# A change to a kernel

A Trainium2 kernel in Tile for eight cores. Each change is traced through the code before it is run; then its result is given, and at the end why.

## The inputs

From the reference program:

~~~python
kernel_name = 'mk_xattn_ffn_d1_seqx_r4_ca4cc9'
~~~

The reference program's inputs, by name, type and shape, before any split over the cores:

~~~text
x: bfloat16 [2, 512, 256]
ctx_1024: bfloat16 [2, 1024, 256]
L0_xattn_W_Q: bfloat16 [256, 256]
L0_xattn_b_Q: bfloat16 [256]
L0_xattn_W_K: bfloat16 [256, 256]
L0_xattn_b_K: bfloat16 [256]
L0_xattn_W_V: bfloat16 [256, 256]
L0_xattn_b_V: bfloat16 [256]
L0_xattn_W_O: bfloat16 [256, 256]
L0_xattn_b_O: bfloat16 [256]
L0_ffn_router_w: bfloat16 [8, 256]
L0_ffn_router_bias: bfloat16 [8]
L0_ffn_sw1: bfloat16 [256, 512]
L0_ffn_sw3: bfloat16 [256, 512]
L0_ffn_sw2: bfloat16 [512, 256]
L0_ffn_ew1: bfloat16 [8, 256, 256]
L0_ffn_ew2: bfloat16 [8, 256, 256]
~~~

## The kernel

This version passes the check below. Lines that stand in the diff are not repeated here, as marked.

~~~python
import numpy as np
from concourse import bass, mybir
from concourse.libnrt import PhysicalAddress, get_dma_mask_from_physical, logical_to_physical_core_id
BF = mybir.dt.bfloat16
FH = mybir.dt.float16
F32 = mybir.dt.float32
I32 = mybir.dt.int32
ACT = mybir.ActivationFunctionType
ALU = mybir.AluOpType
# ... lines 10 to 15 stand in the diff
D = 256
FK = 2 * D
FV = 2 * H * DV
GROUPS = [list(range(8))]
BOUND_SQ = (4.0 * 60.0) ** 2
def input_shard_spec():
    return {
        "x": ("core_a", ("core_b", "hbm"), None),
        "ctx_1024": ("core_a", ("core_b", "hbm"), None),
    }
def arm_phys(arm, r):
    base = arm.logical - arm.logical % 8
    phys = logical_to_physical_core_id(base + r, arm.node_id_4)
    return PhysicalAddress.from_phys(phys, node_id=arm.node_id_4)
def kernel(tc, ins, outs):
    nc = tc.nc
    out = outs[0]
    x = ins["x"][0]
    ctx = ins["ctx_1024"][0]
    W = {k: ins["L0_xattn_W_" + k] for k in "QKVO"}
    bias = {k: ins["L0_xattn_b_" + k] for k in "QKVO"}
    rw, rb = ins["L0_ffn_router_w"], ins["L0_ffn_router_bias"]
    sw1, sw3, sw2 = ins["L0_ffn_sw1"], ins["L0_ffn_sw3"], ins["L0_ffn_sw2"]
    ew1, ew2 = ins["L0_ffn_ew1"], ins["L0_ffn_ew2"]
    with (
        tc.sbuf_pool(name="sb", bufs=1) as sb,
        tc.sbuf_pool(name="wk", bufs=2) as wk,
        tc.psum_pool(name="pss", bufs=2) as pss,
        tc.psum_pool(name="psw", bufs=3) as psw,
        tc.psum_pool(name="psa", bufs=1) as psa,
    ):
        gath = [sb.tile([P, 3, D], BF, name="gath0"), sb.tile([P, 4, D], BF, name="gath1")]
        final = sb.tile([P, D], BF, name="final")
        ko = sb.tile([P, FK], BF, name="ko")
        vo = sb.tile([P, FV], BF, name="vo")
        kp = sb.tile([P, 3, FK], BF, name="kp")
        vp = sb.tile([P, 3, FV], BF, name="vp")
        body(tc, nc, sb, wk, pss, psw, psa, gath, final, ko, vo, kp, vp, x, ctx, W, bias,
             rw, rb, sw1, sw3, sw2, ew1, ew2)
        nc.sync.dma_start(out[0, 0:P, :], final[:])
        nc.scalar.dma_start(out[0, P:4 * P, :].rearrange("(r p) d -> p r d", p=P), gath[0][:])
        nc.sync.dma_start(out[1].rearrange("(r p) d -> p r d", p=P), gath[1][:])
def body(tc, nc, sb, wk, pss, psw, psa, gath, final, ko, vo, kp, vp, x, ctx, W, bias,
         rw, rb, sw1, sw3, sw2, ew1, ew2):
    order = tc.manual_schedule(engines={ET.PE, ET.Activation, ET.DVE, ET.Pool})
    with order:
        x_sb = sb.tile([P, D], BF, name="x_sb")
        ctxn = sb.tile([P, 2, D], BF, name="ctxn")
        wn = {k: sb.tile([P, 2, D], BF, name="wn" + k) for k in "QKVO"}
        def wload(eng, k):
# ... lines 66 to 72 stand in the diff
        wload(nc.scalar, "K")
        with nc.allow_non_contiguous_dma(reason="small bias columns"):
            nc.sync.dma_start(bk[:], bias["K"].rearrange("(c p) -> p c", p=P))
            nc.sync.dma_start(bq[:], bias["Q"].rearrange("(c p) -> p c", p=P))
        wload(nc.sync, "V")
        nc.scalar.preload_act_table_set("natural_log_exp_and_others")
        scr = sb.tile([P, P], BF, name="scr")
        nc.vector.memset(scr[:], 0.0)
        eps = sb.tile([P, 1], F32, name="eps")
        nc.vector.memset(eps[:], 1e-5)
        ident = sb.tile([P, P], BF, name="ident")
        nc.gpsimd.memset(ident[:], 1.0)
        nc.gpsimd.affine_select(ident[:], ident[:], pattern=[[1, P]], compare_op=ALU.is_equal,
                                fill=0.0, base=0, channel_multiplier=-1)
        hm = sb.tile([P, 8], BF, name="hm")
        nc.gpsimd.memset(hm[:], 1.0)
        nc.gpsimd.affine_select(hm[:], hm[:], pattern=[[-DK, 8]], compare_op=ALU.is_ge,
                                fill=0.0, base=0, channel_multiplier=1)
        nc.gpsimd.affine_select(hm[:], hm[:], pattern=[[DK, 8]], compare_op=ALU.is_ge,
                                fill=0.0, base=DK - 1, channel_multiplier=-1)
        hmf = sb.tile([P, 8, P], BF, name="hmf")
        nc.vector.tensor_copy(hmf[:], hm[:].unsqueeze(2).to_broadcast([P, 8, P]))
        idh = sb.tile([P, P], FH, name="idh")
        nc.gpsimd.tensor_copy(idh[:], ident[:])
        kvo_v = vo[:].rearrange("p (k h d) -> p k h d", k=2, h=H)
        nc.gpsimd.memset(kvo_v[:, :, :, DK:DV], 1.0)
# ... lines 99 to 106 stand in the diff
        rb_b = sb.tile([P, 8], BF, name="rb_b")
        nc.gpsimd.dma_start(rb_b[:], rb.rearrange("(o d) -> o d", o=1).to_broadcast([P, 8]))
        sw1_sb = sb.tile([P, 2, 512], BF, name="sw1_sb")
        sw3_sb = sb.tile([P, 2, 512], BF, name="sw3_sb")
        sw2_sb = sb.tile([P, 4, D], BF, name="sw2_sb")
        ew1_sb = sb.tile([P, 8, 2, D], BF, name="ew1_sb")
        ew2_sb = sb.tile([P, 8, 2, D], BF, name="ew2_sb")
        wload(nc.sync, "O")
        nc.sync.dma_start(sw1_sb[:], sw1.rearrange("(k p) h -> p k h", p=P))
        nc.sync.dma_start(sw3_sb[:], sw3.rearrange("(k p) h -> p k h", p=P))
        def transposes(dst, src, idt):
            nc.tensor.transpose(dst, src, idt)
        def dummy(n):
            ps = pss.tile([P, 4, P], F32, name="ps_d", tag="s")
            for _ in range(n):
                nc.tensor.matmul(ps[:], lhsT=scr[:], rhs=scr[:].unsqueeze(1).to_broadcast([P, 4, P]),
                                 start=True, stop=True)
        wT = {k: sb.tile([P, 2, D], BF, name="wT" + k) for k in "QKV"}
        def wtrans(k):
            ps = pss.tile([P, 2, D], BF, name="ps_wv", tag="s") if k == "V" else psw.tile([P, 2, D], BF, name="ps_wt", tag="w")
            for oc in range(2):
                for ic in range(2):
                    nc.tensor.transpose(ps[:, ic, oc * P:(oc + 1) * P], wn[k][:, oc, ic * P:(ic + 1) * P], ident[:])
            return ps
        dummy(6)
        st = sb.tile([P, 6], F32, name="st")
        mv = sb.tile([P, 2], F32, name="mv")
        rs = sb.tile([P, 1], F32, name="rs")
        nc.vector.bn_stats(st[:], x_sb[:])
        nc.vector.bn_aggr(mv[:], st[:])
        nc.scalar.activation(rs[:], mv[:, 1:2], ACT.Ln, bias=eps[:], scale=1.0)
        nc.scalar.activation(rs[:], rs[:], ACT.Exp, bias=0.0, scale=-0.5)
        nc.scalar.copy(wT["Q"][:], wtrans("Q")[:])
        xn = sb.tile([P, D], FH, name="xn")
        nc.vector.tensor_scalar(xn[:], x_sb[:], mv[:, 0:1], rs[:], op0=ALU.subtract, op1=ALU.mult)
        psc = psw.tile([P, 2, D], BF, name="ps_ct", tag="w")
        for ic in range(2):
            for j in range(2):
                nc.tensor.transpose(psc[:, ic, j * P:(j + 1) * P], ctxn[:, j, ic * P:(ic + 1) * P], ident[:])
        ctxT = sb.tile([P, 2, D], BF, name="ctxT")
        nc.vector.tensor_copy(ctxT[:], psc[:])
        psx = psw.tile([P, 2, P], FH, name="ps_xt", tag="w")
        for ic in range(2):
            nc.tensor.transpose(psx[:, ic, :], xn[:, ic * P:(ic + 1) * P], idh[:])
        xnT = sb.tile([P, 2, P], FH, name="xnT")
        nc.scalar.copy(xnT[:], psx[:])
        nc.vector.tensor_copy(wT["K"][:], wtrans("K")[:])
        def kproj(oc, k0, k1):
            ps = psw.tile([P, k1 - k0], F32, name="ps_k", tag="w")
            for ic in range(2):
                nc.tensor.matmul(ps[:], lhsT=wT["K"][:, ic, oc * P:(oc + 1) * P],
                                 rhs=ctxT[:, ic, k0:k1], start=ic == 0, stop=ic == 1)
            if oc == 0:
                nc.scalar.activation(ko[:, k0:k1], ps[:], ACT.Identity, bias=bk[:, 0:1], scale=1.0)
            else:
                nc.vector.tensor_scalar(ko[:, D:2 * D], ps[:], bk[:, 1:2], None, op0=ALU.add)
        qT = sb.tile([P, 2, P], BF, name="qT")
        psq = psw.tile([P, 2, P], F32, name="ps_q", tag="w")
        for oc in range(2):
            for ic in range(2):
                nc.tensor.matmul(psq[:, oc, :], lhsT=wT["Q"][:, ic, oc * P:(oc + 1) * P],
                                 rhs=xnT[:, ic, :], start=ic == 0, stop=ic == 1)
# ... lines 169 to 179 stand in the diff
        qblock(0, 1)
        nc.vector.tensor_copy(wT["V"][:], psv_t[:])
        qblock(1, 0)
        qblock(1, 1)
        def kslot(s):
# ... lines 185 to 211 stand in the diff
        for j in range(2):
# ... lines 213 to 219 stand in the diff
        xl = sb.tile([P, D], BF, name="xl")
        stb = sb.tile([P, 6], F32, name="stb")
        mvb = sb.tile([P, 2], F32, name="mvb")
        cmat = sb.tile([P, 2, D], BF, name="cmat")
        woc = sb.tile([P, 2, D], FH, name="woc")
        woT = sb.tile([P, 2, D], BF, name="woT")
        rwT = sb.tile([P, 2, 8], BF, name="rwT")
        rbt = sb.tile([P, 8], F32, name="rbt")
        iota8 = sb.tile([P, 8], F32, name="iota8")
        onesv = sb.tile([P, P], BF, name="onesv")
        ones1 = sb.tile([P, P], BF, name="ones1")
        def prep_pool():
            nc.gpsimd.memset(cmat[:], -1.0 / D)
            for c in range(2):
                nc.gpsimd.affine_select(cmat[:, c, :], cmat[:, c, :], pattern=[[1, D]], compare_op=ALU.not_equal,
                                        fill=1.0 - 1.0 / D, base=-c * P, channel_multiplier=-1)
            nc.gpsimd.memset(onesv[:], 1.0 / D)
            nc.gpsimd.memset(ones1[:], 1.0)
            nc.gpsimd.iota(iota8[:], pattern=[[1, 8]], base=0, channel_multiplier=0,
                           allow_small_or_imprecise_dtypes=True)
        prep_pool()
        for arm in tc.SwitchCoreId([ET.Pool], n=512):
            rank = arm.logical % 8
            grp = rank - rank % 4
            for i, (own, peer) in enumerate(((ko, kp), (vo, vp))):
                for d in range(1, 4):
                    dst = arm_phys(arm, grp + (rank + d) % 4)
                    mask = get_dma_mask_from_physical(arm.pa.phys, dst.phys)
                    cc.remote_dma(peer[:, d - 1, :], own[:], remote_sem=cc.sems[3 * i + d - 1],
                                  pid=dst.pnc, routing_id=dst.rid, dma_engine_mask=mask)
            for i, peer in enumerate((kp, vp)):
                for s in range(3):
                    src = arm_phys(arm, grp + (rank - s - 1) % 4)
                    m = get_dma_mask_from_physical(src.phys, arm.pa.phys)
                    cc.wait_inc(cc.sems[3 * i + s], bin(m).count("1"), acquire=[peer[:, s, :]])
        kv_cc.__exit__(None, None, None)
        for g in gath:
            nc.gpsimd.memset(g[:], 0.0)
        with tc.collective(replica_groups=GROUPS, shared_outs=[g[:] for g in gath], sems=2, stream="gather") as cc:
            nc.sync.dma_start(sw2_sb[:], sw2.rearrange("(k p) h -> p k h", p=P))
            nc.gpsimd.tensor_tensor(xb[:], x_sb[:], bo_b[:], op=ALU.add)
            for s in range(3):
                nc.gpsimd.tensor_copy(ew1_sb[0:1, 0, 0, s:s + 1], vp[0:1, s, 0:1])
            nc.gpsimd.tensor_copy(ew2_sb[0:1, 0, 0, 0:1], vp[0:1, 2, 0:1])
            for t, src in ((ew1_sb, ew1), (ew2_sb, ew2)):
                nc.sync.dma_start(t[:].rearrange("p e k h -> p (e k) h"), src.rearrange("e (k p) h -> p (e k) h", p=P))
            def prep_a():
                nc.vector.bn_stats(stb[:], xb[:])
                nc.vector.bn_aggr(mvb[:], stb[:])
                nc.gpsimd.tensor_scalar(xbc[:], xb[:], mvb[:, 0:1], None, op0=ALU.subtract)
# ... lines 270 to 280 stand in the diff
            def prep_c():
                ps = psw.tile([P, 2, 8], BF, name="ps_rw", tag="w")
                for c in range(2):
                    nc.tensor.transpose(ps[:, c, :], rwn[:, c * P:(c + 1) * P], ident[0:8, 0:8])
                nc.vector.tensor_scalar(rwT[:], ps[:], -1.0, None, op0=ALU.mult)
                nc.vector.scalar_tensor_tensor(rbt[:], iota8[:], -(2.0 ** -22), rb_b[:], op0=ALU.mult, op1=ALU.add)
            def prep_d(oc):
                if oc == 0:
# ... lines 289 to 295 stand in the diff
            kmx = sb.tile([P, 2, 5], F32, name="kmx")
            sqs = {}
            def norm_sq(s):
                w = P if s == 4 else D
                sq = wk.tile([P, 2, D], BF, name="sqn", bufs=2)
                sh = wk.tile([P, 2, P], BF, name="sqh", bufs=2)
                sqs[s] = so = wk.tile([P, 2, P // 2], BF, name="sqo", bufs=5)
                if s == 4:
                    nc.vector.tensor_copy(blk[:].rearrange("p (h i) -> p h i", h=8), hmf[:, :, 0:DK])
                    kk = qT[:]
                else:
                    kk = kslot(s).rearrange("p (a b) -> p a b", a=2)
                nc.vector.tensor_tensor(sq[:, :, 0:w], kk, kk, op=ALU.mult)
                if s == 4:
                    nc.vector.tensor_tensor(so[:], sq[:, :, 0:w // 2], sq[:, :, w // 2:w], op=ALU.max)
                else:
                    nc.vector.tensor_tensor(sh[:], sq[:, :, 0:w // 2], sq[:, :, w // 2:w], op=ALU.max)
                    nc.vector.tensor_tensor(so[:], sh[:, :, 0:w // 4], sh[:, :, w // 4:w // 2], op=ALU.max)
            def norm_max(s):
                ps = psw.tile([P, 2, P // 2], F32, name="ps_n", tag="w")
                nc.tensor.matmul(ps[:], lhsT=blk[:], rhs=sqs[s][:], start=True, stop=True)
                nc.vector.reduce_max(kmx[:, :, s], ps[:], axis=AX.X)
            okc = sb.tile([P, 2], BF, name="okc")
            oki = sb.tile([P, 1], I32, name="oki")
            km = sb.tile([P, 2], F32, name="km")
            nok = [None]
            def flag_a():
                nc.vector.reduce_max(km[:], kmx[:, :, 0:4], axis=AX.X)
                nc.vector.tensor_tensor(km[:], km[:], kmx[:, :, 4], op=ALU.mult)
                nc.vector.tensor_scalar(okc[:], km[:], BOUND_SQ, None, op0=ALU.is_le)
            def flag_b():
                ps = psw.tile([P, 1], F32, name="ps_f", tag="w")
                for c in range(2):
                    nc.tensor.matmul(ps[:], lhsT=ones1[:], rhs=okc[:, c:c + 1], start=c == 0, stop=c == 1)
                nc.vector.tensor_copy(oki[:], ps[:])
            def flag_c():
# ... lines 332 to 374 stand in the diff
                    attn_s = sb.tile([P, H, DK], FH, name="attn_s")
                    tiles = slow_tiles(sb, pss, psw)
# ... lines 377 to 458 stand in the diff
            for m in range(4):
                nc.tensor.matmul(psh[:], lhsT=hsh[:, m, :], rhs=sw2_sb[:, m, :], start=m == 0, stop=m == 3)
            fin = psa.tile([P, D], F32, name="fin", tag="a")
            acc = sb.tile([P, D], F32, name="acc")
            for g in range(4):
                hc = wk.tile([P, 2, 2, P], BF, name="hc", bufs=4)
                nc.vector.tensor_tensor(hc[:], hts[g][:],
                                        cbb[:, 2 * g:2 * g + 2, :].unsqueeze(2).to_broadcast([P, 2, 2, P]), op=ALU.mult)
                if g == 3:
                    nc.vector.scalar_tensor_tensor(acc[:], psh[:], rcol, x1[:], op0=ALU.mult, op1=ALU.add)
                for e in range(2):
                    for m in range(2):
                        nc.tensor.matmul(fin[:], lhsT=hc[:, e, m, :], rhs=ew2_sb[:, 2 * g + e, m, :],
                                         start=g == 0 and e == 0 and m == 0, stop=g == 3 and e == 1 and m == 1)
            nc.vector.scalar_tensor_tensor(final[:], fin[:], rec2[:], acc[:], op0=ALU.mult, op1=ALU.add)
            for arm in tc.SwitchCoreId([ET.Pool], n=512):
                rank, dst = arm.logical % 8, arm_phys(arm, 0)
                if rank:
                    g = rank // 4
                    mask = get_dma_mask_from_physical(arm.pa.phys, dst.phys)
                    cc.remote_dma(gath[g][:, rank - 4 if g else rank - 1, :], final[:], remote_sem=cc.sems[g],
                                  pid=dst.pnc, routing_id=dst.rid, dma_engine_mask=mask)
                else:
                    cc.wait_entry_barrier(synchronizes=[])
                    for g, ranks in enumerate((range(1, 4), range(4, 8))):
                        tot = 0
                        for r in ranks:
                            m = get_dma_mask_from_physical(arm_phys(arm, r).phys, dst.phys)
                            tot += bin(m).count("1")
                        cc.wait_inc(cc.sems[g], tot, acquire=[gath[g][:]])
def router(nc, sb, el, rbt, comb):
    s = sb.tile([P, 8], F32, name="r_s")
    sel = sb.tile([P, 8], F32, name="r_sel")
    m8 = sb.tile([P, 8], F32, name="r_m8")
    sm = sb.tile([P, 8], F32, name="r_sm")
    den = sb.tile([P, 1], F32, name="r_den")
    tiny = sb.tile([P, 1], F32, name="r_tiny")
    nc.vector.tensor_scalar(s[:], el[:], 1.0, None, op0=ALU.add)
    nc.vector.reciprocal(s[:], s[:])
    nc.vector.tensor_tensor(sel[:], s[:], rbt[:], op=ALU.add)
    nc.vector.max(m8[:], sel[:])
    nc.vector.scalar_tensor_tensor(sm[:], sel[:], m8[:, 1:2], s[:], op0=ALU.is_ge, op1=ALU.mult, accum_out=den[:])
    nc.vector.tensor_scalar(tiny[:], den[:], 1e-9, None, op0=ALU.is_le)
    nc.vector.tensor_scalar(s[:], s[:], tiny[:], None, op0=ALU.max)
    nc.vector.scalar_tensor_tensor(comb[:], sel[:], m8[:, 1:2], s[:], op0=ALU.is_ge, op1=ALU.mult)
    return den, tiny
def gate_factor(nc, sb, den, tiny):
    rec = sb.tile([P, 1], F32, name="r_rec")
    nc.vector.tensor_scalar(den[:], den[:], 1e-9, None, op0=ALU.add)
    nc.vector.scalar_tensor_tensor(rec[:], tiny[:], 2.0, den[:], op0=ALU.mult, op1=ALU.max)
    nc.vector.reciprocal(rec[:], rec[:])
    return rec
def slow_tiles(sb, pss, psw):
    return {
        "s": pss.tile([P, 4, D], F32, name="sl_s", tag="s"),
        "av": pss.tile([P, DV], F32, name="sl_av", tag="s"),
        "pT": psw.tile([P, 8, P], BF, name="sl_pTp", tag="w"),
# ... lines 516 to 527 stand in the diff
    nc.vector.tensor_scalar(mx[:], mx[:], -0.25, None, op0=ALU.mult)
    nc.scalar.activation(pe[:].rearrange("p b k -> p (b k)"), ps[:].rearrange("p s k -> p (s k)"), ACT.Exp,
                         bias=mx[:], scale=0.25)
    for b in range(8):
        nc.tensor.transpose(t["pT"][:, b, :], pe[:, b, :], ident[:])
    nc.vector.tensor_copy(pT[:], t["pT"][:])
    for b in range(8):
        s, kb = divmod(b, 2)
        v = vslot(s)[:, kb, oc * 8:(oc + 1) * 8, :]
        nc.tensor.matmul(pa[:], lhsT=pT[:, b, :], rhs=v[:, bass.ds(h, 1), :].rearrange("p a d -> p (a d)"),
                         start=b == 0, stop=b == 7)
    nc.vector.reciprocal(rc[:], pa[:, DK:DV])
    nc.vector.tensor_scalar(attn_s[:, oc * 8:(oc + 1) * 8, :][:, bass.ds(h, 1), :].rearrange("p a d -> p (a d)"),
                            pa[:, 0:DK], rc[:], None, op0=ALU.mult)
~~~

## The check

Each version is built for the chip and then run in the instruction-level simulator with its race detector on. The run must end, and the outputs must be finite and agree with the reference within bounds. A version can fail by a data race, a semaphore race, a deadlock, NaN or inf, wrong values, a read of memory that it has not written, or a refusal by the build. The simulator fills memory that was never written with NaN and refuses most reads of bytes that still belong to an earlier tile. Tile gives a tile its slot at its first write; tiles of one tag take their slots in the order in which the code first writes them, while other ready work may be reordered; a deadlock over slots is found when the kernel is built.

## Change 1, to the kernel above

~~~diff
--- before.py
+++ after.py
@@ -10,6 +10,7 @@
 AX = mybir.AxisListType
 ET = mybir.EngineType
 P = 128
+Q2 = P // 2
 H = 16
 DK = 16
 DV = DK + 1
@@ -66,7 +67,6 @@
             eng.dma_start(wn[k][:], W[k].rearrange("(n p) d -> p n d", p=P))
         bq = sb.tile([P, 2], BF, name="bq")
         bk = sb.tile([P, 2], BF, name="bk")
-        bv = sb.tile([P, 2], BF, name="bv")
         nc.sync.dma_start(x_sb[:], x[:, :])
         wload(nc.scalar, "Q")
         nc.sync.dma_start(ctxn[:], ctx.rearrange("(n p) d -> p n d", p=P))
@@ -99,8 +99,8 @@
         kv_cc = tc.collective(replica_groups=GROUPS, shared_outs=[kp[:], vp[:]], sems=6)
         cc = kv_cc.__enter__()
         bo_b = sb.tile([P, D], BF, name="bo_b")
-        with nc.allow_non_contiguous_dma(reason="small bias columns"):
-            nc.gpsimd.dma_start(bv[:], bias["V"].rearrange("(c p) -> p c", p=P))
+        bv_b = sb.tile([P, D], BF, name="bv_b")
+        nc.gpsimd.dma_start(bv_b[:], bias["V"].rearrange("(o d) -> o d", o=1).to_broadcast([P, D]))
         nc.gpsimd.dma_start(bo_b[:], bias["O"].rearrange("(o d) -> o d", o=1).to_broadcast([P, D]))
         rwn = sb.tile([8, D], BF, name="rwn")
         nc.gpsimd.dma_start(rwn[:], rw[:, :])
@@ -169,11 +169,11 @@
             nc.scalar.activation(qT[:, oc, :], psq[:, oc, :], ACT.Identity, bias=bq[:, oc:oc + 1], scale=1.0)
             if oc == 0:
                 kproj(0, 0, P)
-        qbd = sb.tile([P, 2, 8, P], BF, name="qbd")
-        def qblock(oc, hh):
-            hs = slice(hh * 4, hh * 4 + 4)
-            nc.vector.tensor_tensor(qbd[:, oc, hs, :], qT[:, oc:oc + 1, :].to_broadcast([P, 4, P]),
-                                    hmf[:, hs, :], op=ALU.mult)
+        qbd = sb.tile([P, 2, 2, 8, Q2], BF, name="qbd")
+        def qblock(oc, a):
+            qs = slice(a * Q2, a * Q2 + Q2)
+            nc.vector.tensor_tensor(qbd[:, oc, a], qT[:, oc:oc + 1, qs].to_broadcast([P, 8, Q2]),
+                                    hmf[:, :, qs], op=ALU.mult)
         kproj(0, P, D)
         psv_t = wtrans("V")
         qblock(0, 0)
@@ -185,27 +185,40 @@
             return ko[:] if s == 0 else kp[:, s - 1, :]
         def vslot(s):
             return (vo[:] if s == 0 else vp[:, s - 1, :]).rearrange("p (k h d) -> p k h d", k=2, h=H)
-        def scores(s, kb, oc, split=None):
-            big = pss.tile([P, 8, P], F32, name="ps_s", tag="s")
-            kt = kslot(s)[:, oc * D + kb * P:oc * D + (kb + 1) * P]
-            halves = [big[:, 0:4, :], big[:, 4:8, :]]
+        def tile_of(s, kb, c):
+            return [(c, 0), (c, 1)] if s == 0 else [(0, c), (1, c)]
+        def scores(s, kb, c, split=None):
+            big = pss.tile([P, 2, 8, Q2], F32, name="ps_s", tag="s")
+            units = tile_of(s, kb, c)
+            def kt(oc, rows):
+                return kslot(s)[rows, oc * D + kb * P:oc * D + (kb + 1) * P]
             if split:
-                halves[0] = split[0].tile([P, 4, P], F32, name="ps_4", tag=split[1])[:]
-            for hh in range(2):
-                nc.tensor.matmul(halves[hh], lhsT=kt, rhs=qbd[:, oc, hh * 4:hh * 4 + 4, :], start=True, stop=True)
-            n = 4 if split else 8
-            pts = [wk.tile([P, n, P], BF, name=f"pt{n}", bufs=4) for _ in range(8 // n)]
-            for pt, src in zip(pts, halves if split else [big[:]]):
-                nc.scalar.activation(pt[:], src, ACT.Exp, bias=0.0, scale=0.25)
-            return pts
-        def pv(s, kb, oc, pts):
+                halves = [split[0].tile([P, 8, Q2], F32, name="ps_4", tag=split[1])[:], big[:, 1]]
+                pts = []
+                for (oc, a), half in zip(units, halves):
+                    nc.tensor.matmul(half, lhsT=kt(oc, slice(0, P)), rhs=qbd[:, oc, a], start=True, stop=True)
+                for half in halves:
+                    pts.append(wk.tile([P, 8, Q2], BF, name="pt4", bufs=4)[:])
+                    nc.scalar.activation(pts[-1], half, ACT.Exp, bias=0.0, scale=0.25)
+                return [[pt[:, 2 * j:2 * j + 2, :] for j in range(4)] for pt in pts]
+            big = big[:].rearrange("p r (u h) q -> p r u h q", u=2)
+            for oc, a in units:
+                for r in range(2):
+                    rows, hs = slice(r * 64, r * 64 + 64), slice(r * 4, r * 4 + 4)
+                    u = a if s == 0 else oc
+                    nc.tensor.matmul(big[:, r, u], lhsT=kt(oc, rows), rhs=qbd[rows, oc, a, hs, :], start=True, stop=True)
+            pt = wk.tile([P, 2, 2, 4, Q2], BF, name="pt8", bufs=4)
+            nc.scalar.activation(pt[:], big, ACT.Exp, bias=0.0, scale=0.25)
+            return [[pt[:, j // 2, u, 2 * (j % 2):2 * (j % 2) + 2, :] for j in range(4)] for u in range(2)]
+        def pv(s, kb, c, pts):
             vv = vslot(s)
-            n = 8 // len(pts)
-            for h in range(8):
-                nc.tensor.matmul(av[oc][:, h, :], lhsT=pts[h // n][:, h % n, :], rhs=vv[:, kb, oc * 8 + h, :],
-                                 start=s == 0 and kb == 0 and h == 0, stop=(s == 3 and kb == 1), skip_group_check=True)
+            for (oc, a), pt in zip(tile_of(s, kb, c), pts):
+                for j in range(4):
+                    h = oc * 8 + 2 * j
+                    nc.tensor.matmul(av[a][:, h // 2, :, :], lhsT=pt[j], rhs=vv[:, kb, h:h + 2, :],
+                                     start=s == 0 and kb == 0 and h == 0, stop=s == 3 and kb == 1, skip_group_check=True)
         pend = [(0, 0, 0, scores(0, 0, 0, (psa, "a")))]
-        av = [psw.tile([P, 8, DV], F32, name="av0", tag="w"), psa.tile([P, 8, DV], F32, name="av1", tag="a")]
+        av = [psw.tile([P, 8, 2, DV], F32, name="av0", tag="w"), psa.tile([P, 8, 2, DV], F32, name="av1", tag="a")]
         kproj(1, 0, D)
         pend.append((0, 1, 0, scores(0, 1, 0)))
         psv = psw.tile([P, 2, D], F32, name="ps_v", tag="w")
@@ -213,7 +226,8 @@
             for ic in range(2):
                 nc.tensor.matmul(psv[:, j, :], lhsT=ctxT[:, ic, j * P:(j + 1) * P],
                                  rhs=wT["V"][:, ic, :], start=ic == 0, stop=ic == 1)
-        nc.vector.tensor_copy(kvo_v[:, :, :, 0:DK], psv[:].rearrange("p j (h d) -> p j h d", h=H))
+        nc.vector.tensor_tensor(kvo_v[:, :, :, 0:DK], psv[:].rearrange("p j (h d) -> p j h d", h=H),
+                                bv_b[:].rearrange("p (o h d) -> p o h d", o=1, h=H).to_broadcast([P, 2, H, DK]), op=ALU.add)
         xb = sb.tile([P, D], F32, name="xb")
         xbc = sb.tile([P, D], F32, name="xbc")
         xh = sb.tile([P, D], BF, name="xh")
@@ -270,11 +284,16 @@
                 nc.gpsimd.tensor_copy(xh[:], xbc[:])
                 nc.gpsimd.tensor_tensor(xl[:], xbc[:], xh[:], op=ALU.subtract)
             pieces = {}
+            wo_p = sb.tile([P, 2, 2, P], BF, name="wo_p")
+            def prep_w():
+                for par in range(2):
+                    nc.vector.tensor_copy(wo_p[:, :, par, :].rearrange("p o (j i) -> p o j i", i=DK),
+                                          wn["O"][:].rearrange("p o (j a i) -> p o j a i", a=2, i=DK)[:, :, :, par, :])
             def prep_b(jc, oc):
                 if oc == 0:
                     pieces["wo"] = psw.tile([P, D], F32, name="ps_wo", tag="w")
                 ps = pieces["wo"]
-                nc.tensor.matmul(ps[:], lhsT=wn["O"][:, oc, jc * P:(jc + 1) * P], rhs=cmat[:, oc, :],
+                nc.tensor.matmul(ps[:], lhsT=wo_p[:, oc, jc, :], rhs=cmat[:, oc, :],
                                  start=oc == 0, stop=oc == 1)
                 if oc == 1:
                     nc.vector.tensor_copy(woc[:, jc, :], ps[:])
@@ -289,7 +308,7 @@
                     pieces["wt"] = psw.tile([P, 2, D], BF, name="ps_wt", tag="w")
                 ps = pieces["wt"]
                 for jc in range(2):
-                    nc.tensor.transpose(ps[:, jc, oc * P:(oc + 1) * P], wn["O"][:, oc, jc * P:(jc + 1) * P], ident[:])
+                    nc.tensor.transpose(ps[:, jc, oc * P:(oc + 1) * P], wo_p[:, oc, jc, :], ident[:])
                 if oc == 1:
                     nc.vector.tensor_copy(woT[:], ps[:])
             blk = sb.tile([P, P], BF, name="blk")
@@ -332,43 +351,78 @@
                 _, (v,) = nc.values_load_multi_w_load_instructions(
                     oki[0:1, 0:1], engines=[ET.PE, ET.Activation, ET.DVE, ET.Pool, ET.SP], min_val=0, max_val=2 * P)
                 nok[0] = v
-            rec = sb.tile([P, H], F32, name="rec")
-            attn = sb.tile([P, H, DK], FH, name="attn")
-            attnT = sb.tile([P, 2, P], FH, name="attnT")
-            def norm_a(c):
-                hs = slice(c * 8, c * 8 + 8)
-                nc.vector.reciprocal(rec[:, hs], av[c][:, :, DK])
-                nc.vector.tensor_tensor(attn[:, hs, :], av[c][:, :, 0:DK], rec[:, hs].unsqueeze(2).to_broadcast([P, 8, DK]),
-                                        op=ALU.mult)
-            def norm_b(c):
-                ps = psw.tile([P, P], FH, name="ps_at", tag="w")
-                nc.tensor.transpose(ps[:], attn[:].rearrange("p h d -> p (h d)")[:, c * P:(c + 1) * P], idh[:])
-                nc.vector.tensor_scalar(attnT[:, c, :], ps[:], bv[:, c:c + 1], None, op0=ALU.add)
+            rec = [sb.tile([P, 8], F32, name=f"rec{a}") for a in range(2)]
+            attn = [sb.tile([P, 8, DK], FH, name=f"attn{a}") for a in range(2)]
+            attnT = [sb.tile([P, 2, Q2], FH, name=f"attnT{a}") for a in range(2)]
+            def norm_a(a):
+                nc.vector.reciprocal(rec[a][:], av[a][:, :, 0, DK])
+                for par in range(2):
+                    r = slice(par * Q2, par * Q2 + Q2)
+                    nc.vector.tensor_tensor(attn[a][r], av[a][r, :, par, 0:DK],
+                                            rec[a][r].unsqueeze(2).to_broadcast([Q2, 8, DK]), op=ALU.mult)
+            def norm_b(a):
+                ps = psw.tile([P, 2, Q2], FH, name="ps_at", tag="w")
+                nc.tensor.transpose(ps[:].rearrange("p a q -> p (a q)"), attn[a][:].rearrange("p j d -> p (j d)"), idh[:])
+                nc.vector.tensor_copy(attnT[a][:], ps[:])
+            xcT = [sb.tile([P, 2, Q2], FH, name=f"xcT{a}") for a in range(2)]
+            sq2 = [sb.tile([P, 2, Q2], BF, name=f"sq2{a}") for a in range(2)]
+            xfT = [sb.tile([P, 2, Q2], FH, name=f"xfT{a}") for a in range(2)]
+            rstd0 = sb.tile([P, Q2], F32, name="rstd0")
+            def resid(a, xc=None):
+                if xc is None:
+                    xc = psw.tile([P, 2, Q2], F32, name="ps_xc", tag="w")[:]
+                for part in range(2):
+                    for dc in range(2):
+                        nc.tensor.matmul(xc[:, dc, :], lhsT=(xh, xl)[part][:, dc * P:(dc + 1) * P],
+                                         rhs=ident[:, a * Q2:(a + 1) * Q2],
+                                         start=part == 0 and dc == 0, stop=False, skip_group_check=True)
+                return xc
+            def oproj(a, xc):
+                for par in range(2):
+                    for dc in range(2):
+                        nc.tensor.matmul(xc[:, dc, :], lhsT=woc[:, par, dc * P:(dc + 1) * P], rhs=attnT[a][:, par, :],
+                                         start=False, stop=par == 1, skip_group_check=True)
+            def var_row(a, var):
+                for dc in range(2):
+                    nc.tensor.matmul(var, lhsT=onesv[:], rhs=sq2[a][:, dc, :], start=dc == 0, stop=dc == 1)
+            def first_a(xc=None):
+                pieces["xc0"] = resid(0, xc)
+            def first_b():
+                oproj(0, pieces["xc0"])
+                nc.vector.tensor_copy(xcT[0][:], pieces["xc0"])
+                nc.vector.tensor_tensor(sq2[0][:], xcT[0][:], xcT[0][:], op=ALU.mult)
+            def first_c(var=None):
+                if var is None:
+                    var = psw.tile([P, Q2], F32, name="ps_var0", tag="w")[:]
+                pieces["var0"] = var
+                var_row(0, var)
+            def first_d():
+                nc.scalar.activation(rstd0[:], pieces["var0"], ACT.Ln, bias=eps[:], scale=1.0)
+                nc.scalar.activation(rstd0[:], rstd0[:], ACT.Exp, bias=0.0, scale=-0.5)
+            def first_e():
+                nc.vector.tensor_tensor(xfT[0][:], xcT[0][:], rstd0[:].unsqueeze(1).to_broadcast([P, 2, Q2]), op=ALU.mult)
             seq = [(0, 0, 1), (0, 1, 1)]
             seq += [(s, kb, 0) for s in (1, 2, 3) for kb in range(2)]
             seq += [(s, kb, 1) for s in (1, 2, 3) for kb in range(2)]
-            extra = {0: [(norm_sq, 4)], 1: [(prep_b, 0, 0), (norm_sq, 0)], 2: [(prep_b, 0, 1)],
+            extra = {0: [(prep_w,), (norm_sq, 4)], 1: [(prep_b, 0, 0), (norm_sq, 0)], 2: [(prep_b, 0, 1)],
                      3: [(prep_b, 1, 0), (norm_sq, 1)], 4: [(prep_b, 1, 1), (norm_sq, 2)], 5: [(prep_d, 0), (norm_sq, 3)],
-                     6: [(prep_d, 1), (norm_max, 4)], 7: [(norm_max, 0), (prep_a,)], 8: [(norm_max, 1)],
-                     9: [(norm_max, 2), (prep_c,)], 10: [(norm_max, 3), (flag_a,)], 11: [(norm_a, 0)],
-                     12: [(norm_b, 0), (flag_b,)], 13: [(flag_c,)]}
-            for i, (s, kb, oc) in enumerate(seq):
-                pend.append((s, kb, oc, scores(s, kb, oc, (psw, "w") if i == len(seq) - 1 else None)))
+                     6: [(prep_d, 1)], 7: [(norm_max, 4), (prep_a,)], 8: [(norm_max, 0)], 9: [(norm_max, 1)],
+                     10: [(norm_a, 0), (norm_max, 2), (norm_max, 3)], 11: [(norm_b, 0), (flag_a,), (first_a,)],
+                     12: [(first_b,), (flag_b,)], 13: [(flag_c,), (first_c,), (prep_c,)]}
+            for i, (s, kb, c) in enumerate(seq):
+                pend.append((s, kb, c, scores(s, kb, c, (psw, "w") if i == len(seq) - 1 else None)))
                 for f, *args in extra.get(i, ()):
                     f(*args)
                 while len(pend) > (3 if i < 4 else 2):
                     pv(*pend.pop(0))
-            xc = psw.tile([P, 2, P], F32, name="ps_xc", tag="w")
-            for part in range(2):
-                for dc in range(2):
-                    ds = slice(dc * P, (dc + 1) * P)
-                    nc.tensor.matmul(xc[:, dc, :], lhsT=(xh, xl)[part][:, ds], rhs=ident[:],
-                                     start=part == 0 and dc == 0, stop=False, skip_group_check=True)
+            first_d()
+            xc = resid(1)
             while pend:
                 pv(*pend.pop(0))
             norm_a(1)
             dummy(2)
             norm_b(1)
+            first_e()
             dummy(1)
             if True:
                 with tc.If(nok[0] < 2 * P):
@@ -377,82 +431,95 @@
                     for oc in range(2):
                         with tc.For_i(0, 8) as h:
                             slow_head(nc, tiles, qbd, kslot, vslot, ident, attn_s, oc, h)
+                    for par in range(2):
+                        nc.vector.tensor_copy(tiles["perm"][:], attn_s[:].rearrange("p (j a) i -> p a j i", a=2)[:, par])
+                        nc.tensor.transpose(tiles["tr"][:, par, :], tiles["perm"][:].rearrange("p j i -> p (j i)"), idh[:])
+                        for a in range(2):
+                            nc.vector.tensor_copy(attnT[a][:, par, :], tiles["tr"][:, par, a * Q2:(a + 1) * Q2])
+                    first_a(tiles["s"][:, 0, 0:P].rearrange("p (c q) -> p c q", c=2))
+                    first_b()
+                    first_c(tiles["s"][:, 2, 0:Q2])
+                    first_d()
+                    first_e()
+            oproj(1, xc)
+            nc.scalar.activation(sq2[1][:], xc, ACT.Square)
+            nc.vector.tensor_copy(xcT[1][:], xc)
+            ps13 = pss.tile([P, 2, 4, P], F32, name="ps_13", tag="s")
+            ph0 = pss.tile([P, 2, 4, P], F32, name="ps_h0", tag="s")
+            def shared_up(pst, wsb, src, a):
+                for m in range(4):
                     for c in range(2):
-                        nc.tensor.transpose(tiles["tr"][:, c, :], attn_s[:].rearrange("p h d -> p (h d)")[:, c * P:(c + 1) * P], idh[:])
-                        nc.vector.tensor_scalar(attnT[:, c, :], tiles["tr"][:, c, :], bv[:, c:c + 1], None, op0=ALU.add)
-            for part in range(2):
+                        nc.tensor.matmul(pst[:, m, a * Q2:(a + 1) * Q2], lhsT=wsb[:, c, m * P:(m + 1) * P],
+                                         rhs=src[a][:, c, :], start=c == 0, stop=c == 1)
+            def up(e0, ph, a):
+                for e in range(2):
+                    for m in range(2):
+                        for c in range(2):
+                            nc.tensor.matmul(ph[:, 2 * e + m, a * Q2:(a + 1) * Q2],
+                                             lhsT=ew1_sb[:, e0 + e, c, m * P:(m + 1) * P],
+                                             rhs=xfT[a][:, c, :], start=c == 0, stop=c == 1)
+            shared_up(ps13[:, 1], sw3_sb, xcT, 0)
+            shared_up(ps13[:, 0], sw1_sb, xfT, 0)
+            var = psw.tile([P, Q2 + 1], F32, name="ps_var", tag="w")
+            var_row(1, var[:, 0:Q2])
+            for a in range(2):
                 for dc in range(2):
-                    nc.tensor.matmul(xc[:, dc, :], lhsT=woc[:, part, dc * P:(dc + 1) * P], rhs=attnT[:, part, :],
-                                     start=False, stop=part == 1, skip_group_check=True)
-            sq2 = sb.tile([P, 2, P], BF, name="sq2")
-            nc.scalar.activation(sq2[:], xc[:], ACT.Square)
-            xcT = sb.tile([P, 2, P], FH, name="xcT")
-            nc.vector.tensor_copy(xcT[:], xc[:])
-            pr = psa.tile([P, D], F32, name="ps_res", tag="a")
-            for c in range(2):
-                nc.tensor.matmul(pr[:], lhsT=attnT[:, c, :], rhs=woT[:, c, :], start=c == 0, stop=c == 1)
-            dummy(1)
-            var = psw.tile([P, P + 1], F32, name="ps_var", tag="w")
-            for dc in range(2):
-                nc.tensor.matmul(var[:, 0:P], lhsT=onesv[:], rhs=sq2[:, dc, :], start=dc == 0, stop=dc == 1)
-            for dc in range(2):
-                nc.tensor.matmul(var[:, P:P + 1], lhsT=sq2[:, dc, :], rhs=onesv[:, 0:1], start=dc == 0, stop=dc == 1)
-            psr = psw.tile([P, 8], F32, name="ps_r", tag="w")
-            for c in range(2):
-                nc.tensor.matmul(psr[:], lhsT=xcT[:, c, :], rhs=rwT[:, c, :], start=c == 0, stop=c == 1)
-            rstd = sb.tile([P, P + 1], F32, name="rstd")
+                    nc.tensor.matmul(var[a * Q2:(a + 1) * Q2, Q2:Q2 + 1], lhsT=sq2[a][:, dc, :], rhs=onesv[:, 0:1],
+                                     start=dc == 0, stop=dc == 1)
+            psr = psa.tile([P, 8], F32, name="ps_r", tag="a")
+            for a in range(2):
+                for c in range(2):
+                    nc.tensor.matmul(psr[a * Q2:(a + 1) * Q2, :], lhsT=xcT[a][:, c, :], rhs=rwT[:, c, :],
+                                     start=c == 0, stop=c == 1)
+            rstd = sb.tile([P, Q2 + 1], F32, name="rstd")
             nc.scalar.activation(rstd[:], var[:], ACT.Ln, bias=eps[:], scale=1.0)
             nc.scalar.activation(rstd[:], rstd[:], ACT.Exp, bias=0.0, scale=-0.5)
-            rcol = rstd[:, P:P + 1]
+            rcol = rstd[:, Q2:Q2 + 1]
             el = sb.tile([P, 8], F32, name="el")
             nc.scalar.activation(el[:], psr[:], ACT.Exp, bias=0.0, scale=rcol)
             nc.scalar.preload_act_table_set("gelu_and_others")
+            up(0, ph0[:, 0], 0)
+            up(2, ph0[:, 1], 0)
+            shared_up(ps13[:, 1], sw3_sb, xcT, 1)
+            nc.vector.tensor_tensor(xfT[1][:], xc, rstd[:, 0:Q2].unsqueeze(1).to_broadcast([P, 2, Q2]), op=ALU.mult)
             x1 = sb.tile([P, D], F32, name="x1")
-            nc.vector.tensor_tensor(x1[:], pr[:], xb[:], op=ALU.add)
-            xfT = sb.tile([P, 2, P], FH, name="xfT")
-            nc.vector.tensor_tensor(xfT[:], xc[:], rstd[:, 0:P].unsqueeze(1).to_broadcast([P, 2, P]), op=ALU.mult)
-            ps13 = pss.tile([P, 2, 4, P], F32, name="ps_13", tag="s")
-            ph0 = pss.tile([P, 2, 4, P], F32, name="ps_h0", tag="s")
-            def shared_up(pst, wsb, rhs):
-                for m in range(4):
-                    for c in range(2):
-                        nc.tensor.matmul(pst[:, m, :], lhsT=wsb[:, c, m * P:(m + 1) * P], rhs=rhs[:, c, :],
-                                         start=c == 0, stop=c == 1)
+            pr = psa.tile([P, D], F32, name="ps_res", tag="a")
+            for a in range(2):
+                for par in range(2):
+                    nc.tensor.matmul(pr[a * Q2:(a + 1) * Q2, :], lhsT=attnT[a][:, par, :], rhs=woT[:, par, :],
+                                     start=par == 0, stop=par == 1)
             hts = []
-            def up(e0, ph=None):
-                if ph is None:
-                    ph = psw.tile([P, 4, P], F32, name="ps_h", tag="w")[:]
-                for e in range(2):
-                    for m in range(2):
-                        for c in range(2):
-                            nc.tensor.matmul(ph[:, 2 * e + m, :], lhsT=ew1_sb[:, e0 + e, c, m * P:(m + 1) * P],
-                                             rhs=xfT[:, c, :], start=c == 0, stop=c == 1)
+            def gelu(ph):
                 ht = wk.tile([P, 2, 2, P], BF, name="ht", bufs=4)
                 nc.scalar.activation(ht[:].rearrange("p e m q -> p (e m) q"), ph, ACT.Gelu, bias=0.0, scale=1.0)
                 hts.append(ht)
             cbb = sb.tile([P, 8, P], BF, name="cbb")
             comb = sb.tile([P, 8], BF, name="comb")
             def combs(g):
-                pcb = ph0[:, 1 - g]
+                pcb = psw.tile([P, 4, P], F32, name="ps_cb", tag="w")[:]
                 for e in range(4):
                     nc.tensor.matmul(pcb[:, e, :], lhsT=comb[:, g * 4 + e:g * 4 + e + 1].to_broadcast([P, P]),
                                      rhs=ident[:], start=True, stop=True)
                 nc.scalar.copy(cbb[:, 4 * g:4 * g + 4, :], pcb)
-            shared_up(ps13[:, 1], sw3_sb, xcT)
-            nc.tensor.matmul(ph0[:, 0], lhsT=scr[:], rhs=scr[:].unsqueeze(1).to_broadcast([P, 4, P]),
-                             start=True, stop=True)
             den, tiny = router(nc, sb, el, rbt, comb)
-            shared_up(ps13[:, 0], sw1_sb, xfT)
+            nc.vector.tensor_tensor(x1[:], pr[:], xb[:], op=ALU.add)
+            shared_up(ps13[:, 0], sw1_sb, xfT, 1)
             ths = sb.tile([P, 4, P], F32, name="ths")
             nc.scalar.activation(ths[:], ps13[:, 0], ACT.Tanh, bias=0.0, scale=0.5)
-            up(0, ph0[:, 0])
+            up(0, ph0[:, 0], 1)
+            gelu(ph0[:, 0])
             nc.vector.scalar_tensor_tensor(ths[:], ths[:], 1.0, ps13[:, 0], op0=ALU.add, op1=ALU.mult)
             hsh = sb.tile([P, 4, P], BF, name="hsh")
             nc.vector.scalar_tensor_tensor(hsh[:], ths[:], 0.5, ps13[:, 1], op0=ALU.mult, op1=ALU.mult)
-            up(2)
-            combs(0)
-            up(4)
-            up(6)
+            up(2, ph0[:, 1], 1)
+            gelu(ph0[:, 1])
+            for e0 in (4, 6):
+                ph = psw.tile([P, 4, P], F32, name="ps_h", tag="w")[:]
+                up(e0, ph, 0)
+                up(e0, ph, 1)
+                if e0 == 4:
+                    combs(0)
+                gelu(ph)
             combs(1)
             rec2 = gate_factor(nc, sb, den, tiny)
             psh = pss.tile([P, D], F32, name="ps_sh", tag="s")
@@ -516,12 +583,16 @@
         "tr": psw.tile([P, 2, P], FH, name="sl_tr", tag="w"),
         "mx": sb.tile([P, 1], F32, name="sl_mx"),
         "rc": sb.tile([P, 1], F32, name="sl_rc"),
+        "q": sb.tile([P, 2, Q2], BF, name="sl_q"),
+        "perm": sb.tile([P, 8, DK], FH, name="sl_perm"),
         "p": sb.tile([P, 8, P], BF, name="sl_p"),
         "pTs": sb.tile([P, 8, P], BF, name="sl_pT"),
     }
 def slow_head(nc, t, qbd, kslot, vslot, ident, attn_s, oc, h):
     ps, pa, mx, rc, pe, pT = t["s"], t["av"], t["mx"], t["rc"], t["p"], t["pTs"]
-    qh = qbd[:, oc, bass.ds(h, 1), :].rearrange("p a q -> p (a q)")
+    for a in range(2):
+        nc.vector.tensor_copy(t["q"][:, a:a + 1, :], qbd[:, oc, a, bass.ds(h, 1), :])
+    qh = t["q"][:].rearrange("p a q -> p (a q)")
     for s in range(4):
         nc.tensor.matmul(ps[:, s, :], lhsT=qh, rhs=kslot(s)[:, oc * D:(oc + 1) * D], start=True, stop=True)
     nc.vector.reduce_max(mx[:], ps[:].rearrange("p s k -> p (s k)"), axis=AX.X)
~~~

### Trace

1. The diff, hunk by hunk.
 - `Q2 = 64`; tile `bv` goes, and `bv_b` [P, D] comes by a Pool-queue broadcast DMA.
 - `qbd` becomes [P, 2, 2, 8, 64], indexed (oc, a, head, query); `qblock(oc, a)`.
 - `scores` / `pv` are rewritten: 64-row matmuls, `pt8` and `pt4` shapes, and `av[a]` [P, 8, 2, 17] (1088 B, one bank).
 - The V copy becomes an add of `bv_b`.
 - `wo_p` and `prep_w` permute W_O by head parity; `prep_b` and `prep_d` read it.
 - `rec`, `attn`, `attnT`, `xcT`, `sq2`, `xfT` split in two; `first_a`..`first_e` are added, and the `extra` table changes.
 - The slow path, `ps13`, `ph0`, `var`, `psr`, `pr`, `combs` and the gelus are reordered; `psr` moves to psa and `ps_cb` to psw.
 - `slow_tiles` gains `q` and `perm`.

2. Bias of V. `nc.gpsimd.dma_start(bv_b[:], ...)` writes all 256 columns on 128 partitions; the add reads it as [P,1,16,16] broadcast to [P,2,16,16], with one PSUM input (`psv`). Columns `0:DK` only are written, so the ones column stays. Since the weights are divided by their sum, adding the bias to V equals adding it afterwards. Peers receive `vo` with the bias already in it, and no printed use of `bv` remains.

3. Scores, first call: (0,0,0) with split. Units are (0,0) and (0,1); `halves` are a psa bank and `big[:, 1]`, each 8×64 fp32 = 2048 B. `qblock(0,0)` and `qblock(0,1)` come before it and fill both halves for oc 0.

4. Scores, middle call: idx 2 = (1,0,0). Units are (0,0) and (1,0), u = oc. The issue order is r0, r1, r0, r1. Do two row tiles meet in one bank? The Trainium skill's PSUM page forbids different row tiles writing one bank at once. Here `big` is [P,2,8,64], so index r steps 2048 B: rows 0-63 always write bank r=0 and rows 64-127 bank r=1. The two u halves of a bank come from one row tile, and both are closed `start=True, stop=True` groups on disjoint columns. Clearing bits leaves the earlier data in place.

5. Is a contraction over 64 rows enough? Heads 0-3 of an oc lie in rows 0-63 and heads 4-7 in rows 64-127; `hs = slice(r*4, r*4+4)` matches them, and `hmf` zeroes the other rows. `pt[:, j // 2, u, 2*(j%2):...]` picks heads 2j and 2j+1: for j=3, r=1, heads 2..3 of that half, which are 6 and 7. The Exp reads and writes contiguous runs on both sides.

6. `pv`. `lhsT=pt[j]` covers 2×64 adjacent columns, giving 128 output partitions (parity, query); rhs is [P,2,17], and the output `av[a][:, h // 2, :, :]` is [P,2,17]. The stationary view has two free dims; its columns are contiguous, so one step describes them.
 Start flags: (0,0,0) issues h=0 for a=0 and for a=1, one start per bank. All other heads find their bits clear and overwrite, and later slots accumulate. For (0,0,c=1), h starts at 8, so there is no second start. Counts match.

7. When is `av[0]` complete? From i=4 on two entries stay pending, so idx 7 = (3,1,0) is popped at the end of i=9. `norm_a(0)` runs in the extras of i=10. Idx 8 onward have c=1 and write only `av[1]`. Nothing is missed.

8. `norm_a`: `av[a][:, :, 0, DK]` is the ones column of head 2j; on parity-1 rows it still sums that row's weights, as every head's column is 1. The multiply takes rows 64-127 with `par=1` from PSUM and `rec` at the same start partition. After transposition `attnT[a][:, par, q]` has rows (j, d), and `wo_p[:, oc, jc, :]` has columns (j, i) of heads 2j+jc. These orders agree, and `prep_w` (i=0) precedes `prep_b` (i=1).

9. psw slots (three). i=1: `ps_wo`, then `av0`. i=5-6: `ps_wt` with `av0`. i=7-9: one `ps_n` at a time beside `av0`. i=10: `av0` is let go by DVE before the new `ps_n` tiles. i=11: `ps_at`, `ps_xc`; i=12: `ps_f`. i=13: `ps_4`, `ps_var0`, `ps_rw`; each has a reader already placed (Exp, `first_d`, DVE) when `resid(1)` asks for a slot. Then `xc`, `ps_at`; in the slow branch `xc`, `sl_pTp`, `sl_tr`: three. Afterwards `xc`, `var`. No owner depends on a later PE instruction stuck behind its request.

10. psa has one slot: `ps_4`, `av1`, `psr`, `pr`, `fin`. `psr` needs `norm_a(1)`; `pr` needs `el`, whose ACT inputs come from `var` and `psr`, issued earlier on PE; `fin` needs `x1`. pss: `ps_13` and `ph0` follow the dummies and the slow tiles; `psh` waits for the last read of the older one. The ACT chain `combs(0)` copy then gelu needs `comb`, whose router precedes the `ths` operations on DVE. The chain has no cycle.

11. Residual. `resid` starts only at part 0, dc 0; dc 1 overwrites on clear bits; `oproj` continues with `start=False` in the same bank. `xh` / `xl` come from `prep_a` (i=7), `first_a` runs at i=11, `first_b` at i=12 after `norm_b(0)`. `var_row` and `first_d` / `first_e` precede the readers of `xfT[0]`.

12. Halves by partition: `psr`, `pr` and `var[..., Q2:Q2+1]` write partitions 0-63 and 64-127 as column tiles 0 and 64, which the Trainium skill allows in one bank. Each start clears bits on its own quadrants, and the row group in `var[:, 0:Q2]` is already closed. `ps13` and `ph0` receive query columns 0:64 then 64:128, with closed c-pairs, before Tanh, `hsh` and gelu read them. Every column is written before it is read; the gelu order 0,2,4,6 keeps the `hts` indices.

13. Slow branch: `q` joins the two query halves before the 128-column matmul; `perm` separates parities; `xc0` lies in bank 0 and `var0` at `[:, 2]`, offset 2048 B, bank 1. `first_b`..`first_e` rebuild `xcT[0]`, `sq2[0]`, `rstd0` and `xfT[0]`. `oproj(1, xc)` follows the branch and sees the replaced `attnT[1]`.

14. Weighing. No ordering, slot, bank or layout fault was found. The riskiest new access is the pair of 64-row matmuls, closed by `big[:, r, u]` giving each row tile its own bank; after it comes the two-dim stationary view in `pv`, which the Trainium skill does not forbid. The forecast is that the version will pass.

Verdict before the run: it passes the check (chance of passing: 76 in 100).

### Result

The version passed the check.

## Why change 1 passed

A near version deadlocked:

~~~text
concourse.bass_interp.DeadlockException: Deadlock detected!
Tile sl_pTp_6829 (needed by I-6825, BassTileConditionalBlock from kernel.py::429) is waiting for a slot of tag 'w' of pool 'psw' (bufs=3); only 1 of that tag's slots is held (by ps_xc_6792), but this control-flow block can't start until as many are free as its body uses.
If the tiles on a line above must be live at the same time, raise bufs= for their tag or give some of them another tag.
Core 0, ins I-6937, InstMatmult from kernel.py::386 deadlocked waiting for instruction I-6915, InstTensorCopy from kernel.py::439 to complete in instruction I-6937
[cut]
~~~

From that version to this one (the hunks that bear on the fault; 6 others are left out):

~~~diff
--- before.py
+++ after.py
@@ -373,6 +369,7 @@
             xfT = [sb.tile([P, 2, Q2], FH, name=f"xfT{a}") for a in range(2)]
             rstd0 = sb.tile([P, Q2], F32, name="rstd0")
-            def resid(a):
-                xc = psw.tile([P, 2, Q2], F32, name="ps_xc", tag="w")
+            def resid(a, xc=None):
+                if xc is None:
+                    xc = psw.tile([P, 2, Q2], F32, name="ps_xc", tag="w")[:]
                 for part in range(2):
                     for dc in range(2):
@@ -389,15 +386,17 @@
                 for dc in range(2):
                     nc.tensor.matmul(var, lhsT=onesv[:], rhs=sq2[a][:, dc, :], start=dc == 0, stop=dc == 1)
-            def first_a():
-                pieces["xc0"] = resid(0)
+            def first_a(xc=None):
+                pieces["xc0"] = resid(0, xc)
             def first_b():
                 oproj(0, pieces["xc0"])
-                nc.vector.tensor_copy(xcT[0][:], pieces["xc0"][:])
+                nc.vector.tensor_copy(xcT[0][:], pieces["xc0"])
                 nc.vector.tensor_tensor(sq2[0][:], xcT[0][:], xcT[0][:], op=ALU.mult)
-            def first_c():
-                pieces["var0"] = psw.tile([P, Q2], F32, name="ps_var0", tag="w")
-                var_row(0, pieces["var0"][:])
+            def first_c(var=None):
+                if var is None:
+                    var = psw.tile([P, Q2], F32, name="ps_var0", tag="w")[:]
+                pieces["var0"] = var
+                var_row(0, var)
             def first_d():
-                nc.scalar.activation(rstd0[:], pieces["var0"][:], ACT.Ln, bias=eps[:], scale=1.0)
+                nc.scalar.activation(rstd0[:], pieces["var0"], ACT.Ln, bias=eps[:], scale=1.0)
                 nc.scalar.activation(rstd0[:], rstd0[:], ACT.Exp, bias=0.0, scale=-0.5)
             def first_e():
@@ -438,9 +437,12 @@
                         for a in range(2):
                             nc.vector.tensor_copy(attnT[a][:, par, :], tiles["tr"][:, par, a * Q2:(a + 1) * Q2])
-                    for f in (first_a, first_b, first_c, first_d, first_e):
-                        f()
+                    first_a(tiles["s"][:, 0, 0:P].rearrange("p (c q) -> p c q", c=2))
+                    first_b()
+                    first_c(tiles["s"][:, 2, 0:Q2])
+                    first_d()
+                    first_e()
             oproj(1, xc)
-            nc.scalar.activation(sq2[1][:], xc[:], ACT.Square)
-            nc.vector.tensor_copy(xcT[1][:], xc[:])
+            nc.scalar.activation(sq2[1][:], xc, ACT.Square)
+            nc.vector.tensor_copy(xcT[1][:], xc)
             ps13 = pss.tile([P, 2, 4, P], F32, name="ps_13", tag="s")
             ph0 = pss.tile([P, 2, 4, P], F32, name="ps_h0", tag="s")
~~~

The place most likely to break was the `psw` budget around `with tc.If(nok[0] < 2 * P)`. `xc = resid(1)` takes a `w` slot before the block and is still used after it (`oproj(1, xc)` accumulates into it; Square, `xcT[1]` and `xfT[1]` read it). With `bufs=3`, two slots are free.

The rule comes from the message: this control-flow block cannot start "until as many are free as its body uses".

In this version the body names two `w` tiles, `sl_pTp` and `sl_tr`, which fit. The fallback's residual and variance go into the branch's own `s` tile: `first_a(tiles["s"][:, 0, 0:P].rearrange(...))` and `first_c(tiles["s"][:, 2, 0:Q2])`, with `if xc is None` and `if var is None` skipping the `psw.tile` calls. Their offsets, 0 and 2048 B, lie in different banks.

The near version called all five helpers without arguments, so its body also took `ps_xc` and `ps_var0` from `w`: four tiles in all. The message names `sl_pTp_6829` waiting with one slot held by `ps_xc_6792`, likely `resid(1)`'s tile. The message does not print the number required, but it must exceed the two free. That slot is released only after the block, so neither can move. The wait on I-6915 is likely a consequence.

The trace in hindsight. The forecast was right. Step 9 decided it: "in the slow branch `xc`, `sl_pTp`, `sl_tr`: three" is the exact budget, and step 13 saw that `xc0` and `var0` live in the `s` tile. Step 14 ranked the 64-row matmuls as riskiest, while the near version's run broke on the slots. Step 9 counted slots without stating that here the block needs the slots of both its body's `w` tiles free at entry; that rule comes from the message. The pass settles, for the build and the simulator, the slot order, the two-dimensional stationary view of `pv` and the half-partition writes. It settles nothing about row tiles sharing a bank on the chip; by the code, `big[:, r, u]` keeps them apart.

To carry over. When helpers are called again inside a Tile `If` body, count every tile they allocate per tag and add the tiles of that tag held across the block. Where a tile that the body does not use is held across the block, as `xc` is here, the sum must fit `bufs`, or the helper must be handed space that the branch already owns.
